# A change to a kernel

A Trainium2 kernel in raw Bass. Each change is traced through the code before it is run; then its result is given, and at the end why.

## The inputs

From the reference program:

~~~python
kernel_name = 'mk_vit_tower_postln_d1_tok_img768_r4_ded6db'
~~~

The reference program's inputs, by name, type and shape:

~~~text
x: float32 [64, 3, 224, 224]
L0_tok_Wp: float32 [192, 768]
L0_tok_bp: float32 [192]
L0_attn_bias: float32 []
L0_attn_Wq: float32 [192, 192]
L0_attn_bq: float32 [192]
L0_attn_Wk: float32 [192, 192]
L0_attn_bk: float32 [192]
L0_attn_Wv: float32 [192, 192]
L0_attn_bv: float32 [192]
L0_attn_Wo: float32 [192, 192]
L0_attn_bo: float32 [192]
L0_ffn_slots: float32 [64, 192]
L0_ffn_scale: float32 [64]
L0_ffn_fc1_weight: float32 [64, 192, 768]
L0_ffn_fc1_bias: float32 [64, 768]
L0_ffn_fc2_weight: float32 [64, 768, 192]
L0_ffn_fc2_bias: float32 [64, 192]
L0_ffn_norm_weight: float32 [192]
~~~

## The kernel

This version passes the check below. Parts that the changes do not touch are left out, as marked.

~~~python
from contextlib import ExitStack
from collections import namedtuple
import concourse.bass as bass
from concourse import mybir
F32 = mybir.dt.float32
BF16 = mybir.dt.bfloat16
ALU = mybir.AluOpType
ACT = mybir.ActivationFunctionType
AX_X = mybir.AxisListType.X
NB, NTOK, D = 64, 196, 192
PATCH = 768
HEADS, HD = 12, 16
NS, F = 64, 768
TT = 2
TP = NTOK // TT
KT = 2
KP = D // KT
# ... lines 18 to 23 left out
PARTS = 3
# ... lines 25 to 28 left out
SBUF_WORDS = 53200
NPAIR = NS // 2
At = namedtuple("At", "n half par")
def nxt(b):
    return At(b.n + 1, b.half + b.par % 2, (b.par + 1) % 2)
def prv(b):
    return At(b.n - 1, b.half - 1 + b.par % 2, (b.par + 1) % 2)
def at(n):
    return At(n, n // 2, n % 2)
def later(b, n):
# ... lines 39 to 46 stand in the diff
LOWEST = -3.4028234e38
Ringed = namedtuple("Ringed", "n half par turn ring")
def ringed(i, u):
    return Ringed(RING * i + u, 2 * i + u // 2, u % 2, i + u // RING, u % RING)
class Step:
    def __init__(self, i, u):
        self.i, self.u = i, u
    def has(self, lag):
        return not isinstance(self.i, int) or 0 <= RING * self.i + self.u - lag < NPAIR
    def back(self, lag):
        return ringed(self.i, self.u - lag)
def route(engine, step):
    for n in range(-1, 2 * RING):
        step(Step(n // RING, n % RING))
    with engine.Fori(2, NPAIR // RING - 1) as i:
        for u in range(RING):
            step(Step(i, u))
    for u in range(RING + 4):
        step(Step(NPAIR // RING - 1, u))
class Layout:
    def __init__(self, arena, start):
        self.arena, self.at = arena, start
    def take(self, parts, *dims):
# ... lines 70 to 72 left out
        ap = self.arena[0:parts, self.at:self.at + size]
# ... lines 74 to 80 left out
    def take_bf16(self, parts, *dims):
# ... lines 82 to 86 left out
        return self.take(parts, size // 2).bitcast(BF16).rearrange(
            f"p ({' '.join(names)}) -> p {' '.join(names)}", **kw)
def vit_tower(nc, x, wp, bp, attn_bias, wqk, bqk, wv, bv, wo, bo, slots, scale, w1, w2, b2,
              norm_w, norm_c, ident_d, out):
    qk_dram = nc.dram_tensor("qk_parts", (2, MT, PARTS, 128, NTOK), BF16, kind="Internal").ap()
    lc_dram = nc.dram_tensor("logit_coefficients", (NB, NTOK), F32, kind="Internal").ap()
    y2_dram = nc.dram_tensor("slot_outputs", (NPAIR, 2, NB, D), F32, kind="Internal").ap()
    with ExitStack() as ctx:
        def sem(name):
            return ctx.enter_context(nc.semaphore(name))
        arena = ctx.enter_context(nc.sbuf_tensor("arena", [128, SBUF_WORDS], F32))
        psum = ctx.enter_context(nc.psum_tensor("psum", [128, 8 * BANK], F32))
        def bank(i, n=1):
# ... lines 100 to 104 left out
        bp_c = keep.take(128, 2)
        nw_c = keep.take(KP, KT)
        bqk_c = keep.take(128, MT)
        slwT = keep.take(KP, KT, NS)
# ... lines 109 to 117 left out
        y_words, c_words, w_words = KT * NB * NS, NPAIR * NTOK, 2 * KT * F + 2 * FK * D
        big_at = SBUF_WORDS - (y_words + c_words + 2 * w_words)
        big = Layout(arena, big_at)
        comb = big.take(128, NPAIR, NTOK)
        yT = big.take(KP, KT, NB, NS)
        w_at = big.at
        w1_s, w2_s = [], []
        for _ in range(2):
            w1_s.append(big.take(KP + 1, 2, 2, KT, F // 2))
            w2_s.append(big.take(128, 2, FK, D))
        assert tab.at <= big_at
        p1 = Layout(arena, big_at)
        xs = [p1.take(128, PK, NTOK) for _ in range(2)]
        wp_s = p1.take(128, PK, D)
        wqk_s = p1.take(KP, KT, MT * 128)
        wv_s = p1.take(KP, KT, D)
        wo_s = p1.take(128, 2, D)
        hT = [p1.take(KP, KT, NTOK) for _ in range(2)]
        parts = [p1.take_bf16(128, n, PARTS, NTOK) for n in (2, 1)]
        rest = [p1.take(128, n, NTOK) for n in (2, 1)]
        stacks = [[p1.take_bf16(STACK, HEADS, NTOK) for _ in range(2)] for _ in range(2)]
        vz = [p1.take(TP, TT, PAIRS * 4, HD) for _ in range(2)]
        sig = p1.take(TP, PAIRS, 2, TT, NTOK)
        aT = p1.take(128, 2, NTOK)
# ... lines 142 to 152 left out
        hT2 = [p2.take(KP, 2, KT, NTOK) for _ in range(2)]
        lcb = [p2.take(128, NTOK) for _ in range(2)]
        zs = [p2.take(128, NTOK) for _ in range(2)]
        pt = [p2.take(128, NTOK) for _ in range(2)]
# ... lines 157 to 164 left out
        yst = [p3.take(KP + 1, KT, 2, NB) for _ in range(2)]
# ... lines 166 to 170 left out
        cst = [p4.take(128, NTOK) for _ in range(RING)]
# ... lines 172 to 178 left out
        ps_av, ps_x, ps_y, ps_z = bank(4), bank(5), bank(6), bank(7)
        def tiles(b, p, n):
            return b[0:p, 0:2 * n].rearrange("p (t n) -> p t n", t=2)
        const_in = sem("const_in")
        x_in = [sem("x_in0"), sem("x_in1")]
        (tok_done, hT_ready, qk01_done, qk2_done, qk01_high, qk2_high, qk01_rest, qk2_rest, qk01_mid, qk2_mid, qk01_parts,
         qk2_parts, v_done, v_ready, tr_done,
         hb_ready, sc_done, sig_done, av_done, aT_ready, o_done, r_ready, st_ready, mv_ready, u_ready,
         ss_ready, kept) = (sem(n) for n in (
             "tok_done", "hT_ready", "qk01_done", "qk2_done", "qk01_high", "qk2_high", "qk01_rest", "qk2_rest", "qk01_mid",
# ... lines 189 to 195 stand in the diff
            "tables_dve", "tables_act", "slT_done", "slwT_ready"))
        lcT_done, lcT_ready, lc_out = sem("lcT_done"), sem("lcT_ready"), sem("lc_out")
        lc_in = [sem("lc_in0"), sem("lc_in1")]
        h1_ready = [sem("h1_ready0"), sem("h1_ready1")]
        (h1_kept, hT2_done, hT2_ready, lg_done, zs_ready, nmt_ready, zr_done, mx_ready, zm_ready,
         ez_ready, sm_ready, rc_ready, en_ready, pt_ready, rzt_ready, pn_ready, d_done, dr_ready, e_done,
         comb_ready, y_done, ys_ready, yT_done, yT_ready) = (sem(n) for n in (
             "h1_kept", "hT2_done", "hT2_ready", "lg_done", "zs_ready", "nmt_ready", "zr_done",
             "mx_ready", "zm_ready", "ez_ready", "sm_ready", "rc_ready", "en_ready", "pt_ready",
             "rzt_ready", "pn_ready", "d_done", "dr_ready", "e_done", "comb_ready", "y_done", "ys_ready",
             "yT_done", "yT_ready"))
        w1_in = [[sem(f"w1_in{q}_{half}") for half in range(2)] for q in range(2)]
        w2_in = [[sem(f"w2_in{q}_{half}") for half in range(2)] for q in range(2)]
        b2_in, y2_biased = sem("b2_in"), sem("y2_biased")
        (yst_ready, ones_set, fc1_half, fc1_done, hid_ready, hidT_done, hidT_ready, fc2_half, fc2_done,
         y2_ready) = (sem(n) for n in (
             "yst_ready", "ones_set", "fc1_half", "fc1_done", "hid_ready", "hidT_done", "hidT_ready",
             "fc2_half", "fc2_done", "y2_ready"))
        y2_out = [sem("y2_out0"), sem("y2_out1")]
        y2_in = [sem(f"y2_in{u}") for u in range(RING)]
        (cst_ready, cm_done, rf_ready, st4_ready, mv4_ready, sd4_ready, rs4_ready, nm4_ready, ob_ready) = (
            sem(n) for n in ("cst_ready", "cm_done", "rf_ready", "st4_ready", "mv4_ready", "sd4_ready",
                             "rs4_ready", "nm4_ready", "ob_ready"))
        out_done = [sem(f"out_done{u}") for u in range(RING)]
        consts = [
            (wp_s, wp), (bp_c, bp), (wqk_s, wqk), (bqk_c, bqk),
# ... lines 222 to 225 left out
        for tile, row in ((bv_b, bv), (bo_b, bo), (nw_b, norm_w)):
            for t in range(TT):
                consts.append((tile[:, t, :], row.rearrange("(a d) -> a d", a=1).to_broadcast([TP, D])))
        CONSTS = 16 * len(consts)
# ... lines 230 to 232 left out
        def _(sp):
# ... lines 234 to 237 left out
            def restack(b, fresh=False):
                for w, made in ((0, qk01_parts), (1, qk2_parts)):
                    if w == 0 and not fresh:
                        sp.wait_ge(stack_in[b.par], 16 * 2 * len(Q_STACK) * b.half)
                    sp.wait_ge(made, b.n + 1)
                    sp.dma_start(qk_dram[b.par, (0, 2)[w]:(2, MT)[w]].rearrange("m c p n -> p (m c) n"),
                                 parts[w].rearrange("p m c n -> p (m c) n")).then_inc(parts_out[w], 16)
                if not fresh:
# ... lines 246 to 248 left out
                for w, order in ((0, Q_STACK), (1, K_STACK)):
                    src = qk_dram[b.par].rearrange("m c (w f h) n -> c w f m (h n)", w=2, f=HD)
                    for i, part in enumerate(order):
                        sp.dma_start(stacks[w][b.par][HD * i:HD * (i + 1)].rearrange("p (m h) n -> p m (h n)", m=MT),
                                     src[part, w]).then_inc(stack_in[b.par], 16)
            for n in range(2):
                sp.dma_start(xs[n], x[n]).then_inc(x_in[n], 16)
                for tile, src in (consts[0:4] if n == 0 else consts[4:]):
                    sp.dma_start(tile, src).then_inc(const_in, 16)
            def step(b, more=True, fresh=False):
                if more:
                    load_x(nxt(nxt(b)))
                restack(b, fresh)
            step(at(0), fresh=True)
            step(at(1), fresh=True)
            with sp.Fori(1, NB // 2 - 1) as i:
                step(At(2 * i, i, 0))
                step(At(2 * i + 1, i, 1))
            step(at(NB - 2), more=False)
            step(at(NB - 1), more=False)
            def load_w1(j):
                for half, used in enumerate((fc1_half, fc1_done)):
                    if later(j, 2):
                        sp.wait_ge(used, j.n - 1)
                    sp.dma_start(w1_s[j.par][:, half].rearrange("p s k f -> p s (k f)"),
                                 w1[bass.ds(2 * j.n, 2), half].rearrange("s p k f -> p s (k f)")
                                 ).then_inc(w1_in[j.par][half], 16)
            def load_w2(j):
                for half, used in enumerate((fc2_half, fc2_done)):
                    if later(j, 2):
                        sp.wait_ge(used, j.n - 1)
                    ks = slice(half * (FK // 2), (half + 1) * (FK // 2))
                    sp.dma_start(w2_s[j.par][:, :, ks, :].rearrange("p s k d -> p s (k d)"),
                                 w2[bass.ds(2 * j.n, 2), :, ks, :].rearrange("s p k d -> p s (k d)")
                                 ).then_inc(w2_in[j.par][half], 16)
# ... lines 284 to 287 left out
            def load_lc(p):
                if later(p, 2):
                    sp.wait_ge(zs_ready, p.n - 1)
                for u in range(2):
                    sp.dma_start(lcb[p.par][NS * u:NS * u + NS, :],
                                 lc_dram[bass.ds(2 * p.n + u, 1), :].to_broadcast([NS, NTOK])
# ... lines 294 to 301 left out
            with sp.Fori(1, NPAIR // 2) as i:
                load_lc(At(2 * i, i, 0))
                load_lc(At(2 * i + 1, i, 1))
# ... lines 305 to 311 left out
            def step(j, w1_too=True):
                ahead = nxt(nxt(j))
                if w1_too:
                    load_w1(nxt(ahead))
                load_w2(ahead)
                store_y2(j)
            with sp.Fori(0, NPAIR // 2 - 2) as i:
                step(At(2 * i, i, 0))
                step(At(2 * i + 1, i, 1))
            step(at(NPAIR - 4))
            step(at(NPAIR - 3), w1_too=False)
# ... lines 323 to 328 left out
            def load_y2(i):
                if later(i, RING):
# ... lines 331 to 337 left out
            with sp.Fori(1, NPAIR // RING) as i:
# ... lines 339 to 342 left out
        @block.tensor
        def _(pe):
            mm, tr = nc.tensor.matmul, nc.tensor.transpose
            def tok(b, part):
                if part == 0:
                    if b.par == 0:
                        for landed in x_in:
                            pe.wait_ge(landed, 16 * (b.half + 1))
                    if later(b, 2):
                        pe.wait_ge(v_ready, b.n)
                    elif b.n == 1:
                        pe.wait_ge(hT_ready, 1)
                if b.par == 0 and part == 0:
                    for k in range(PK):
                        for u in range(2):
                            mm(ps_x[64 * u:64 * u + 64, NTOK:2 * NTOK], wp_s[:, k, 128:D], xs[u][:, k, :],
                               start=k == 0, stop=k == PK - 1)
                ks = range(PK) if b.par == 0 else range(part * (PK // 2), (part + 1) * (PK // 2))
                if b.par == 1 or part == 1:
                    for k in ks:
                        last = mm(ps_x[:, 0:NTOK], wp_s[:, k, 0:128], xs[b.par][:, k, :],
                                  start=k == 0, stop=k == PK - 1)
                if part == 1:
                    last.then_inc(tok_done, 1)
            def qk_tiles(b, tiles_in, bankap, done):
                for i, m in enumerate(tiles_in):
                    for k in range(KT):
                        last = mm(bankap[:, i * NTOK:(i + 1) * NTOK], wqk_s[:, k, m * 128:(m + 1) * 128],
                                  hT[b.par][:, k, :], start=k == 0, stop=k == KT - 1)
                last.then_inc(done, 1)
            def qk01(b):
                pe.wait_ge(hT_ready, b.n + 1)
                if later(b, 3):
                    pe.wait_ge(r_ready, b.n - 2)
                elif b.n == 1:
                    pe.wait_ge(qk01_rest, 1)
                qk_tiles(b, (0, 1), ps_y, qk01_done)
            def qk2(b):
                if later(b, 2):
                    pe.wait_ge(hb_ready, b.n)
                elif b.n == 1:
                    pe.wait_ge(qk2_rest, 1)
                qk_tiles(b, (2,), ps_z, qk2_done)
            def by_token(lhs, w, bankap, done):
                o = tiles(bankap, TP, D)
                for t in range(TT):
                    for k in range(KT):
                        last = mm(o[:, t, :], lhs[:, k, t * TP:(t + 1) * TP], w[:, k, :],
                                  start=k == 0, stop=k == KT - 1)
# ... lines 392 to 397 stand in the diff
            def h_transposed1(b):
                pe.wait_ge(qk2_rest, max(b.n + 1, 2) if isinstance(b.n, int) else b.n + 1)
                if not later(b, 2) and b.n == 1:
                    pe.wait_ge(hb_ready, 1)
                o = tiles(ps_z, TP, D)
                for t in range(TT):
                    for k in range(KT):
                        last = tr(o[:, t, k * KP:(k + 1) * KP], hT[b.par][:, k, t * TP:(t + 1) * TP],
                                  ident[0:KP, 0:KP])
                last.then_inc(tr_done, 1)
            def scores(b, g, first=False):
                if g == 0:
                    pe.wait_ge(stack_in[b.par], 16 * 2 * len(Q_STACK) * (b.half + 1))
                if not (first and g < 2):
                    pe.wait_ge(sig_done, 6 * b.n + g - 1)
                q_st, k_st = stacks[0][b.par], stacks[1][b.par]
                for a in range(2):
                    h = 2 * g + a
                    for t in range(TT):
                        last = mm(ps_sc[g % 2][0:TP, a, t * NTOK:(t + 1) * NTOK],
                                  k_st[:, h, t * TP:(t + 1) * TP], q_st[:, h, :],
                                  start=True, stop=True)
                last.then_inc(sc_done, 1)
            def attend(b, half, first=False):
                pe.wait_ge(sig_done, 6 * b.n + (4, 6)[half])
                if half == 0:
                    pe.wait_ge(v_ready, b.n + 1)
                    if not first:
                        pe.wait_ge(aT_ready, b.n)
                def strip(c, g, a, t, start, stop):
                    vt = vz[b.par][:, t, 4 * g + 2 * a:4 * g + 2 * a + 2, :]
                    return mm(ps_av[32 * c:32 * c + 32, half * NTOK:(half + 1) * NTOK],
                              vt.rearrange("p a f -> p (a f)"), sig[:, g, a, t, :], start=start, stop=stop)
                if half == 0:
                    for a in range(2):
                        for t in range(TT):
                            for c in range(STRIPS):
                                last = strip(c, c, a, t, a == 0 and t == 0, a == 1 and t == TT - 1)
                else:
                    for t in range(TT):
                        for c in range(STRIPS):
                            last = strip(c, STRIPS + c // 2, c % 2, t, t == 0, t == TT - 1)
                last.then_inc(av_done, 1)
            def o_proj(b):
                pe.wait_ge(aT_ready, b.n + 1)
                pe.wait_ge(qk01_rest, min(b.n + 3, NB) if isinstance(b.n, int) else b.n + 3)
                by_token(aT, wo_s, ps_y, o_done)
            def step(b, first=False, project_next=True, value_next=True):
                ahead = nxt(nxt(b))
                scores(b, 0, first)
                if not first:
                    attend(prv(b), 1)
                if value_next:
                    values(nxt(b))
                scores(b, 1, first)
                if value_next:
                    h_transposed1(nxt(b))
                if project_next:
                    tok(ahead, 0)
                scores(b, 2)
                if project_next:
                    tok(ahead, 1)
                scores(b, 3)
                if not first:
                    o_proj(prv(b))
                scores(b, 4)
                attend(b, 0, first)
                if project_next:
                    qk01(ahead)
                scores(b, 5)
                if project_next:
                    qk2(ahead)
            pe.wait_ge(const_in, CONSTS)
            for n in range(2):
                for part in range(2):
                    tok(at(n), part)
                qk01(at(n))
                qk2(at(n))
            values(at(0))
            h_transposed1(at(0))
            step(at(0), first=True)
            with pe.Fori(0, NB // 2 - 2) as i:
                step(At(2 * i + 1, i, 1))
                step(At(2 * i + 2, i + 1, 0))
            step(at(NB - 3))
            step(at(NB - 2), project_next=False)
            step(at(NB - 1), project_next=False, value_next=False)
            attend(at(NB - 1), 1)
            o_proj(at(NB - 1))
            pe.wait_ge(r_ready, NB)
# ... lines 488 to 491 left out
            for k in range(KT):
                last = tr(ps_y[0:KP, k * NS:(k + 1) * NS], slot_sq[:, k * KP:(k + 1) * KP], ident[0:NS, 0:NS])
            last.then_inc(slT_done, 1)
            pe.wait_ge(slwT_ready, 1)
            def h_transposed(p):
                for s in h1_ready:
                    pe.wait_ge(s, p.n + 1)
                if later(p, 1):
                    pe.wait_ge(hT2_ready, p.n)
                for u in range(2):
                    o = tiles(bank(u), KP, NTOK)
                    for k in range(KT):
                        for t in range(TT):
                            last = tr(o[:, k, t * TP:(t + 1) * TP], h1s[p.ring][:, u, t, k * KP:(k + 1) * KP],
                                      ident[0:TP, 0:TP])
                last.then_inc(hT2_done, 1)
            def logits(p):
                pe.wait_ge(hT2_ready, p.n + 1)
                if later(p, 1):
                    pe.wait_ge(zs_ready, p.n)
                for k in range(KT):
                    for u in range(2):
                        last = mm(bank(2)[NS * u:NS * u + NS, 0:NTOK], slwT[:, k, :], hT2[p.par][:, u, k, :],
                                  start=k == 0, stop=k == KT - 1)
                last.then_inc(lg_done, 1)
            def logit_rows(p):
                pe.wait_ge(zs_ready, p.n + 1)
                if later(p, 1):
# ... lines 520 to 523 left out
            def weights_transposed(p):
                pe.wait_ge(pn_ready, p.n + 1)
                if later(p, 1):
# ... lines 527 to 531 left out
                if later(p, 1):
# ... lines 533 to 536 left out
            def slot_inputs(p):
                pe.wait_ge(dr_ready, p.n + 1)
                if later(p, 1):
# ... lines 540 to 545 left out
            def y_transposed(p):
                pe.wait_ge(ys_ready, p.n + 1)
                if later(p, 1):
                    pe.wait_ge(yT_ready, p.n)
                for k in range(KT):
                    last = tr(bank(7)[0:KP, 2 * NS * k:2 * NS * (k + 1)], ys[p.par][:, k * KP:(k + 1) * KP], ident)
# ... lines 552 to 561 left out
            def fc1(j, fresh=False):
                pe.wait_ge(yst_ready, j.n + 1)
                if not fresh:
                    pe.wait_ge(hid_ready, j.n - 1)
                for half in range(2):
                    pe.wait_ge(w1_in[j.par][half], 16 * (j.half + 1))
                    for k in range(KT):
                        K = KP + 1 if k == KT - 1 else KP
                        for s in range(2):
                            last = mm(bank(2 * j.par + half)[64 * s:64 * s + 64, 0:F // 2],
                                      yst[j.par][0:K, k, s, :],
                                      w1_s[j.par][0:K, half, s, k, :],
                                      start=k == 0, stop=k == KT - 1)
                    last.then_inc((fc1_half, fc1_done)[half], 1)
            def hidden_transposed(j):
                pe.wait_ge(hid_ready, j.n + 1)
                if later(j, 1):
# ... lines 579 to 582 left out
            def fc2(j):
                pe.wait_ge(hidT_ready, j.n + 1)
                if later(j, 1):
                    pe.wait_ge(y2_ready, j.n)
                for half in range(2):
                    pe.wait_ge(w2_in[j.par][half], 16 * (j.half + 1))
                    for k in range(half * (FK // 2), (half + 1) * (FK // 2)):
# ... lines 590 to 592 left out
                    last.then_inc((fc2_half, fc2_done)[half], 1)
            def expert(j, last=False, fresh=False):
                hidden_transposed(j)
                if not last:
                    fc1(nxt(j), fresh)
                fc2(j)
            fc1(at(0), fresh=True)
            expert(at(0), fresh=True)
            with pe.Fori(0, NPAIR // 2 - 1) as i:
                expert(At(2 * i + 1, i, 1))
                expert(At(2 * i + 2, i + 1, 0))
            expert(at(NPAIR - 1), last=True)
            def combine(i):
                pe.wait_ge(y2_biased, i.n + 1)
                pe.wait_ge(cst_ready, i.n + 1)
                if later(i, RING):
# ... lines 609 to 619 left out
            with pe.Fori(1, NPAIR // RING) as i:
# ... lines 621 to 623 left out
        def _(act):
            fn = nc.scalar.activation
            def sigmoid(b, g, first=False):
                act.wait_ge(sc_done, 6 * b.n + g + 1)
                if not first:
                    act.wait_ge(av_done, 2 * b.n + g // STRIPS - 1)
                fn(sig[:, g].rearrange("p a t n -> p a (t n)"), ps_sc[g % 2][0:TP, :, 0:TT * NTOK],
                   ACT.Sigmoid, bias=abias, scale=float(D) ** -0.5).then_inc(sig_done, 1)
            def h_out(b):
# ... lines 633 to 645 stand in the diff
                    act.wait_ge(parts_out[w], 16 * b.n)
                for i in range((2, 1)[w]):
                    m = 2 * w + i
                    last = fn(parts[w][:, i, 0, :], (ps_y, ps_z)[w][:, i * NTOK:(i + 1) * NTOK],
                              ACT.Identity, bias=bqk_c[:, m:m + 1])
                last.then_inc((qk01_high, qk2_high)[w], 1)
            def step(b, first=False, project_next=True):
                ahead = nxt(nxt(b))
                for g in range(3):
                    sigmoid(b, g, first)
# ... lines 656 to 661 stand in the diff
                sigmoid(b, 5, first)
                if project_next:
                    high_part(ahead, 1)
# ... lines 665 to 670 stand in the diff
            with act.Fori(0, NB // 2 - 2) as i:
                step(At(2 * i + 1, i, 1))
                step(At(2 * i + 2, i + 1, 0))
            step(at(NB - 3))
            step(at(NB - 2), project_next=False)
            step(at(NB - 1), project_next=False)
            act.wait_ge(tables_dve, 1)
            fn(lcoef, tmp, ACT.Sqrt).then_inc(tables_act, 1)
            act.wait_ge(tables_dve, 2)
            fn(slot_s[:, 1:2], slot_s[:, 0:1], ACT.Sqrt).then_inc(tables_act, 1)
            act.wait_ge(tables_dve, 7)
            fn(lcoef, tmp, ACT.Sqrt).then_inc(tables_act, 1)
            fn(ssu, ssu, ACT.Sqrt).then_inc(tables_act, 1)
            def normalise(p):
                if later(p, 4):
                    act.wait_ge(y_done, p.n - 3)
                    act.wait_ge(h1_kept, p.n - 3)
                for t in range(TT):
                    row = bass.ds(4 * p.n + t, 1)
                    last = fn(h1s[p.ring][:, 0, t, :], res[:, row, :].rearrange("p a d -> p (a d)"),
                              ACT.Identity, bias=nmr[:, row], scale=rstd[:, row])
                last.then_inc(h1_ready[0], 1)
            def hT2_out(p):
                act.wait_ge(hT2_done, p.n + 1)
                if later(p, 2):
                    act.wait_ge(lg_done, p.n - 1)
                fn(hT2[p.par].rearrange("p u k n -> p u (k n)"),
                   bank(0, 2).rearrange("p (u n) -> p u n", u=2)[0:KP, :, 0:KT * NTOK],
                   ACT.Identity).then_inc(hT2_ready, 1)
            def exp_slots(p):
                act.wait_ge(zm_ready, p.n + 1)
                fn(ez[p.par], ez[p.par], ACT.Exp).then_inc(ez_ready, 1)
            def exp_tokens(p):
                act.wait_ge(nmt_ready, p.n + 1)
                if later(p, 2):
                    act.wait_ge(d_done, p.n - 1)
                fn(pt[p.par], zs[p.par], ACT.Exp, bias=nmt[p.par], accum_out=zt[p.par]).then_inc(pt_ready, 1)
            def comb_out(p):
                act.wait_ge(e_done, p.n + 1)
                fn(comb[:, bass.ds(p.n, 1), :].rearrange("p a n -> p (a n)"),
                   bank(5)[:, 0:NTOK], ACT.Copy).then_inc(comb_ready, 1)
            def y_out(p):
                act.wait_ge(y_done, p.n + 1)
                if later(p, 2):
                    act.wait_ge(yT_done, p.n - 1)
                fn(ys[p.par], bank(6)[:, 0:D], ACT.Copy).then_inc(ys_ready, 1)
            def yT_out(p):
                act.wait_ge(yT_done, p.n + 1)
                for k in range(KT):
                    last = fn(yT[:, k, bass.ds(2 * p.n, 2), :].rearrange("p u s -> p (u s)"),
                              bank(7)[0:KP, 2 * NS * k:2 * NS * (k + 1)], ACT.Copy, scale=nw_c[:, k:k + 1])
# ... lines 722 to 729 left out
            def gelu(j):
                act.wait_ge(fc1_done, j.n + 1)
                if later(j, 1):
                    act.wait_ge(hidT_done, j.n)
                fn(hid.rearrange("p (h f) -> p h f", h=2),
# ... lines 735 to 737 left out
            with act.Fori(0, NPAIR // 2 - 1) as i:
                gelu(At(2 * i + 1, i, 1))
                gelu(At(2 * i + 2, i + 1, 0))
            gelu(at(NPAIR - 1))
            def root(i):
                act.wait_ge(mv4_ready, i.n + 1)
                fn(sd4[i.ring], mv4[i.ring][:, :, 1], ACT.Sqrt, bias=eps_c).then_inc(sd4_ready, 1)
            def final(i):
                act.wait_ge(nm4_ready, i.n + 1)
                if later(i, RING):
                    act.wait_ge(out_done[i.ring], 16 * i.turn)
                for t in range(4):
                    last = fn(ob[i.ring][:, t, :], rf[i.ring][:, t, :], ACT.Identity,
                              bias=nm4[i.ring][:, t:t + 1], scale=rs4[i.ring][:, t:t + 1])
# ... lines 752 to 758 left out
            with act.Fori(1, NPAIR // RING - 1) as i:
# ... lines 760 to 767 left out
        def _(pool):
            copy = nc.gpsimd.tensor_copy
            nc.gpsimd.memset(eps_c, EPS)
            for v in vz:
                last = nc.gpsimd.memset(v, 0.0)
            last.then_inc(vz_zero, 1)
            def keep_rows(b):
                pool.wait_ge(r_ready, b.n + 1)
                copy(res[:, bass.ds(2 * b.n, 2), :], rt[b.par]).then_inc(kept, 1)
                pool.wait_ge(mv_ready, b.n + 1)
# ... lines 778 to 802 stand in the diff
                        pool.wait_ge(s, RING * i + u + 1)
                    copy(res[:, bass.ds(2 * TT * (RING * i + u), 2 * TT), :],
                         h1s[u].rearrange("p u t d -> p (u t) d")).then_inc(h1_kept, 1)
            pool.wait_ge(yT_ready, NPAIR)
            pool.wait_ge(comb_ready, NPAIR)
            pool.wait_ge(h1_kept, NPAIR)
            for n, y in enumerate(yst):
                nc.gpsimd.memset(y[KP:KP + 1], 1.0).then_inc(ones_set, 1)
                pool.wait_ge(ones_set, n + 1)
            def stage_y(j, fresh=False):
                if not fresh:
                    pool.wait_ge(fc1_done, j.n - 1)
                for k in range(KT):
                    last = copy(yst[j.par][0:KP, k], yT[:, k, :, bass.ds(2 * j.n, 2)].rearrange("p b s -> p s b"))
# ... lines 817 to 819 left out
            with pool.Fori(1, NPAIR // 2) as i:
                stage_y(At(2 * i, i, 0))
                stage_y(At(2 * i + 1, i, 1))
            def stage_c(i):
                if later(i, RING):
                    pool.wait_ge(cm_done, i.n - RING + 1)
                copy(cst[i.ring], comb[:, bass.ds(i.n, 1), :].rearrange("p a n -> p (a n)")).then_inc(cst_ready, 1)
# ... lines 827 to 833 left out
            with pool.Fori(1, NPAIR // RING) as i:
# ... lines 835 to 837 left out
        def _(dve):
            v = nc.vector
            def rests(b, w):
                done, ready = (qk01_high, qk2_high)[w], (qk01_rest, qk2_rest)[w]
                dve.wait_ge(done, b.n + 1)
                if later(b, 1):
                    dve.wait_ge((qk01_parts, qk2_parts)[w], b.n)
                for i in range((2, 1)[w]):
                    m = 2 * w + i
                    last = v.scalar_tensor_tensor(out=rest[w][:, i, :],
                                                  in0=(ps_y, ps_z)[w][:, i * NTOK:(i + 1) * NTOK],
# ... lines 849 to 856 stand in the diff
                dve.wait_ge(v_done, b.n + 1)
                if later(b, 2):
                    dve.wait_ge(av_done, 2 * b.n - 2)
                dst = vz[b.par].rearrange("p t (g a) f -> p (t g) a f", a=4)[:, :, 0:4:3, :]
                v.tensor_tensor(dst, ps_x[0:TP, 0:TT * D].rearrange("p (g a f) -> p g a f", a=2, f=HD),
                                bv_b.rearrange("p t (g a f) -> p (t g) a f", a=2, f=HD),
                                ALU.add).then_inc(v_ready, 1)
            def h_rows(b):
                dve.wait_ge(tr_done, b.n + 1)
                v.tensor_tensor(hb[b.par], tiles(ps_z, TP, D), bo_b, ALU.add).then_inc(hb_ready, 1)
            def attention_out(b, first=False):
                dve.wait_ge(av_done, 2 * b.n + 2)
# ... lines 869 to 880 stand in the diff
                last.then_inc(st_ready, 1)
                apart(dve, vz_zero, 1)
                dve.wait_ge(st_ready, b.n + 1)
                for t in range(TT):
                    last = v.bn_aggr(mvt[b.par][:, t, :], st[:, t, :])
                last.then_inc(mv_ready, 1)
                dve.wait_ge(mv_ready, b.n + 1)
                for t in range(TT):
                    last = v.scalar_tensor_tensor(out=ut[:, t, :], in0=rt[b.par][:, t, :],
                                                  scalar=mvt[b.par][:, t, 0:1], in1=nw_b[:, t, :],
                                                  op0=ALU.subtract, op1=ALU.mult)
                last.then_inc(u_ready, 1)
                dve.wait_ge(u_ready, b.n + 1)
                for t in range(TT):
                    last = v.tensor_tensor_reduce(out=ut[:, t, :], in0=ut[:, t, :], in1=ut[:, t, :], scale=1.0,
                                                  scalar=0.0, op0=ALU.mult, op1=ALU.add,
                                                  accum_out=sst[b.par][:, t:t + 1])
                last.then_inc(ss_ready, 1)
                dve.wait_ge(ss_ready, b.n + 1)
            def step(b, first=False, early=False, project_next=True, value_next=True):
                if not first:
                    attention_out(prv(b), first=early and b.n == 1)
# ... lines 903 to 924 stand in the diff
            step(at(1), early=True)
            step(at(2), early=True)
            with dve.Fori(1, NB // 2 - 2) as i:
                step(At(2 * i + 1, i, 1))
                step(At(2 * i + 2, i + 1, 0))
            step(at(NB - 3))
# ... lines 931 to 936 stand in the diff
                made[0] += 1
                ins.then_inc(tables_dve, 1)
                dve.wait_ge(tables_dve, made[0])
            def rooted(n):
                dve.wait_ge(tables_act, n)
            dve.wait_ge(kept, 3 * NB)
            table(v.tensor_scalar(tmp, mv[:, :, 1], EPS, None, ALU.add))
            table(v.tensor_tensor_reduce(out=slot_sq, in0=slot_rows, in1=slot_rows, scale=1.0, scalar=0.0,
                                         op0=ALU.mult, op1=ALU.add, accum_out=slot_s[:, 0:1]))
# ... lines 946 to 968 left out
            for k in range(KT):
                last = v.tensor_scalar(slwT[:, k, :], ps_y[0:KP, k * NS:(k + 1) * NS], nw_c[:, k:k + 1], None,
                                       ALU.mult)
            last.then_inc(slwT_ready, 1)
            def normalise(p):
                if later(p, 4):
# ... lines 975 to 981 left out
            def logits_waits(p):
                dve.wait_ge(lg_done, p.n + 1)
                dve.wait_ge(lc_in[p.par], 32 * p.half + 32)
                if later(p, 2):
                    dve.wait_ge(zr_done, p.n - 1)
                    dve.wait_ge(pt_ready, p.n - 1)
            def logits_out(p):
                v.tensor_tensor_reduce(out=zs[p.par], in0=bank(2)[:, 0:NTOK], in1=lcb[p.par], scale=1.0,
# ... lines 990 to 993 left out
            def slot_max(p):
# ... lines 995 to 998 left out
                if later(p, 2):
# ... lines 1000 to 1018 left out
            def dispatch_rows(p):
                dve.wait_ge(d_done, p.n + 1)
                if later(p, 2):
# ... lines 1022 to 1033 left out
            def hidden_out(j):
                dve.wait_ge(hidT_done, j.n + 1)
                if later(j, 1):
# ... lines 1037 to 1039 left out
            def y2_rows(j, fresh=False):
                dve.wait_ge(fc2_done, j.n + 1)
                if not fresh:
                    dve.wait_ge(y2_out[j.par], 16 * j.half)
                v.tensor_copy(y2o[j.par], bank(6)[:, 0:D]).then_inc(y2_ready, 1)
            def expert(j, fresh=False):
                hidden_out(j)
                y2_rows(j, fresh)
            expert(at(0), True)
            expert(at(1), True)
            with dve.Fori(1, NPAIR // 2) as i:
                expert(At(2 * i, i, 0))
                expert(At(2 * i + 1, i, 1))
            def pair(i, first=False, last=False):
                if not last:
                    dve.wait_ge(cm_done, i.n + 1)
                    if later(i, RING):
# ... lines 1057 to 1061 left out
                if not first:
# ... lines 1063 to 1070 left out
                if not first:
# ... lines 1072 to 1074 left out
                if not last:
                    apart(dve, vz_zero, 1)
# ... lines 1077 to 1081 left out
            for u in range(RING):
                pair(ringed(0, u), first=u == 0)
            with dve.Fori(1, NPAIR // RING) as i:
# ... lines 1085 to 1087 left out
def kernel(**inputs):
# ... lines 1089 to 1093 left out
    def rows(w, tiles):
        return w.reshape(tiles, w.shape[0] // tiles, -1).transpose(1, 0, 2)
    def by_head(w):
        return w.reshape(-1, MT, 1, HPT, HD).transpose(0, 1, 2, 4, 3)
    w1 = a["L0_ffn_fc1_weight"].reshape(NS, KT, KP, 2, F // 2)
    b1 = np.zeros((NS, 2, 1, KT, F // 2), w1.dtype)
    b1[:, :, 0, KT - 1] = a["L0_ffn_fc1_bias"].reshape(NS, 2, F // 2)
    turned = np.r_[0:KP, D - (128 - KP):D, KP:D - (128 - KP)]
# ... lines 1102 to 1105 left out
    arrays = {
        "x": x.reshape(NB, PK, 128, NTOK).transpose(0, 2, 1, 3),
# ... lines 1108 to 1124 left out
        "norm_c": a["L0_ffn_norm_weight"].reshape(KT, KP).T,
# ... lines 1126 to 1129 left out
    for name, arr in arrays.items():
        arr = np.ascontiguousarray(arr)
        feeds[f"in_{name}"] = arr
        aps.append(nc.dram_tensor(f"in_{name}", arr.shape, mybir.dt.from_np(arr.dtype), kind="ExternalInput").ap())
    out = nc.dram_tensor("out", (NB, NTOK, D), F32, kind="ExternalOutput").ap()
# ... lines 1135 to 1137 left out
~~~

## The check

Each version is built for the chip and then run in the instruction-level simulator with its race detector on. The run must end, and the outputs must be finite and agree with the reference within bounds. A version can fail by a data race, a semaphore race, a deadlock, NaN or inf, wrong values, a read of memory that it has not written, or a refusal by the build. The simulator fills memory that was never written with NaN and refuses most reads of bytes that still belong to an earlier tile.

## Change 1, to the kernel above

~~~diff
--- before.py
+++ after.py
@@ -39,8 +39,6 @@
     return not isinstance(b.n, int) or b.n >= n
 def apart(engine, done, value):
     engine.wait_ge(done, value)
-def count(engine, value):
-    return value if isinstance(value, int) else engine.to_reg(value)
 SLOTS_AT = 16
 LCOEF_AT = 13
 RING = 4
@@ -189,7 +187,7 @@
              "qk2_mid", "qk01_parts", "qk2_parts", "v_done",
              "v_ready", "tr_done", "hb_ready", "sc_done", "sig_done", "av_done", "aT_ready", "o_done",
              "r_ready", "st_ready", "mv_ready", "u_ready", "ss_ready", "kept"))
-        vz_zero = sem("vz_zero")
+        vz_zero, next_ready = sem("vz_zero"), sem("next_ready")
         parts_out = [sem("qk01_parts_out"), sem("qk2_parts_out")]
         stack_in = [sem("stack_in0"), sem("stack_in1")]
         tables_dve, tables_act, slT_done, slwT_ready = (sem(n) for n in (
@@ -392,6 +390,8 @@
                 last.then_inc(done, 1)
             def values(b):
                 pe.wait_ge(hT_ready, max(b.n + 1, 2) if isinstance(b.n, int) else b.n + 1)
+                if b.par == 0:
+                    pe.wait_ge(next_ready, b.half + 1)
                 if not later(b, 2) and b.n == 1:
                     pe.wait_ge(v_ready, 1)
                 by_token(hT[b.par], wv_s, ps_x, v_done)
@@ -633,13 +633,16 @@
                 act.wait_ge(tok_done, b.n + 1)
                 if later(b, 2):
                     act.wait_ge(tr_done, b.n)
-                moves = [(b.par, slice(0, KP), 0, slice(0, KP), 0), (b.par, slice(64, KP), 1, slice(KP, 128), 0)]
+                moves = [(slice(0, KP), 0, slice(0, KP), 0), (slice(64, KP), 1, slice(KP, 128), 0)]
                 if b.par == 0:
-                    moves += [(u, slice(0, 64), 1, slice(64 * u, 64 * u + 64), 1) for u in range(2)]
-                for image, dst, tile, src, part in moves:
-                    last = fn(hT[image][dst, tile, :], ps_x[src, part * NTOK:(part + 1) * NTOK], ACT.Identity,
+                    moves.append((slice(0, 64), 1, slice(0, 64), 1))
+                for dst, tile, src, part in moves:
+                    last = fn(hT[b.par][dst, tile, :], ps_x[src, part * NTOK:(part + 1) * NTOK], ACT.Identity,
                               bias=bp_c[src, part:part + 1])
                 last.then_inc(hT_ready, 1)
+            def next_h_out(b):
+                fn(hT[1][0:64, 1, :], ps_x[64:128, NTOK:2 * NTOK], ACT.Identity,
+                   bias=bp_c[64:128, 1:2]).then_inc(next_ready, 1)
             def high_part(b, w):
                 act.wait_ge((qk01_done, qk2_done)[w], b.n + 1)
                 if later(b, 1):
@@ -656,6 +659,8 @@
                 if project_next:
                     h_out(ahead)
                 sigmoid(b, 3, first)
+                if project_next and ahead.par == 0:
+                    next_h_out(ahead)
                 sigmoid(b, 4, first)
                 if project_next:
                     high_part(ahead, 0)
@@ -665,6 +670,8 @@
             act.wait_ge(const_in, CONSTS)
             for n in range(2):
                 h_out(at(n))
+                if n == 0:
+                    next_h_out(at(n))
                 high_part(at(n), 0)
                 high_part(at(n), 1)
             step(at(0), first=True)
@@ -778,25 +785,9 @@
                 copy(mv[:, bass.ds(2 * b.n, 2), :], mvt[b.par]).then_inc(kept, 1)
                 pool.wait_ge(ss_ready, b.n + 1)
                 copy(ssu[:, bass.ds(2 * b.n, 2)], sst[b.par]).then_inc(kept, 1)
-            def middle_part(b):
-                made_n = count(pool, b.n + 1)
-                for w, (rests, mid) in enumerate(((qk01_rest, qk01_mid), (qk2_rest, qk2_mid))):
-                    apart(pool, const_in, CONSTS)
-                    pool.wait_ge(rests, made_n)
-                    copy(parts[w][:, :, 1, :], rest[w]).then_inc(mid, 1)
-            for n in range(2):
-                middle_part(at(n))
-            middle_part(at(2))
-            with pool.Fori(1, NB // 2 - 1) as i:
-                for b in (At(2 * i, i, 0), At(2 * i + 1, i, 1)):
-                    keep_rows(prv(prv(b)))
-                    middle_part(nxt(b))
-            for b in (at(NB - 2), at(NB - 1)):
-                keep_rows(prv(prv(b)))
-                if b.n < NB - 1:
-                    middle_part(nxt(b))
-            keep_rows(at(NB - 2))
-            keep_rows(at(NB - 1))
+            with pool.Fori(0, NB // 2) as i:
+                keep_rows(At(2 * i, i, 0))
+                keep_rows(At(2 * i + 1, i, 1))
             with pool.Fori(0, NPAIR // RING) as i:
                 for u in range(RING):
                     for s in h1_ready:
@@ -849,8 +840,11 @@
                                                   scalar=bqk_c[:, m:m + 1], in1=parts[w][:, i, 0, :],
                                                   op0=ALU.add, op1=ALU.subtract)
                 last.then_inc(ready, 1)
-            def low_part(b, w):
-                dve.wait_ge((qk01_mid, qk2_mid)[w], b.n + 1)
+            def lower_parts(b, w):
+                mid = (qk01_mid, qk2_mid)[w]
+                dve.wait_ge((qk01_rest, qk2_rest)[w], b.n + 1)
+                v.tensor_copy(parts[w][:, :, 1, :], rest[w]).then_inc(mid, 1)
+                dve.wait_ge(mid, b.n + 1)
                 v.tensor_tensor(parts[w][:, :, 2, :], rest[w], parts[w][:, :, 1, :], ALU.subtract
                                 ).then_inc((qk01_parts, qk2_parts)[w], 1)
             def v_out(b):
@@ -869,12 +863,13 @@
                 if not first:
                     dve.wait_ge(o_done, b.n)
                 v.tensor_copy(aT, tiles(ps_av, 128, NTOK)).then_inc(aT_ready, 1)
-            def finish(b, early=False):
+            def residual(b, early=False):
                 dve.wait_ge(o_done, b.n + 1)
                 dve.wait_ge(hb_ready, b.n + 1)
                 if not early:
                     dve.wait_ge(kept, 3 * b.n - 3)
                 v.tensor_tensor(rt[b.par], tiles(ps_y, TP, D), hb[b.par], ALU.add).then_inc(r_ready, 1)
+            def finish(b):
                 dve.wait_ge(r_ready, b.n + 1)
                 for t in range(TT):
                     last = v.bn_stats(st[:, t, :], rt[b.par][:, t, :])
@@ -903,22 +898,22 @@
                 if value_next:
                     v_out(nxt(b))
                 if not first:
-                    finish(prv(b), early=early)
+                    residual(prv(b), early=early)
                 if value_next:
                     h_rows(nxt(b))
+                if not first:
+                    finish(prv(b))
                 if project_next:
                     ahead = nxt(nxt(b))
                     for w in range(2):
                         rests(ahead, w)
-                    for w in range(2):
-                        low_part(ahead, w)
+                        lower_parts(ahead, w)
             dve.wait_ge(const_in, CONSTS)
             dve.wait_ge(vz_zero, 1)
             for n in range(2):
-                rests(at(n), 0)
-                rests(at(n), 1)
-                low_part(at(n), 0)
-                low_part(at(n), 1)
+                for w in range(2):
+                    rests(at(n), w)
+                    lower_parts(at(n), w)
             v_out(at(0))
             h_rows(at(0))
             step(at(0), first=True)
@@ -931,6 +926,7 @@
             step(at(NB - 2), project_next=False)
             step(at(NB - 1), project_next=False, value_next=False)
             attention_out(at(NB - 1))
+            residual(at(NB - 1))
             finish(at(NB - 1))
             made = [0]
             def table(ins):
~~~

### Trace

1. The hunks, in diff order.
 - `count` is removed.
 - Semaphore `next_ready` is added.
 - PE `values(b)` gains, for even b, a wait on `next_ready` of `b.half + 1`.
 - ACT `h_out` loses the move of `ps_x[64:128, NTOK:2*NTOK]` into `hT[1][0:64, 1, :]`. `next_h_out` does it after the `hT_ready` increment.
 - ACT `step` calls `next_h_out(ahead)` after `sigmoid(b, 3)` for even ahead. The prologue calls it after `h_out(at(0))`.
 - Pool loses `middle_part`, and its loop runs `keep_rows` only.
 - DVE `lower_parts` makes the middle part and the low part.
 - DVE `finish` is split into `residual` and `finish`, with `h_rows` between them. The prologue and the tail follow.

2. `count` and the Pool loop. The printed uses of `count` are all in the removed `middle_part`; left-out lines cannot be judged. `Fori(0, NB // 2)` calls `keep_rows` for b = 0 to 63, three `kept` increments each, 192 in all. `dve.wait_ge(kept, 3 * NB)` asks for 192. `residual(b)` asks for 3b-3: for b = 2 that is 3 (image 0 kept), for b = 63 it is 186 (images 0 to 61). The double buffers `rt`, `mvt` and `sst` are therefore free before reuse. The `apart` wait on `const_in` leaves Pool, but `keep_rows` reads only DVE results, and those follow DVE's own `const_in` wait. The counts agree.

3. Middle part on DVE. Who protects `parts[w][:, :, 1, :]` against the outgoing DMA of the previous image? ACT `high_part` waits `act.wait_ge(parts_out[w], 16 * b.n)` before raising the high semaphore, and `rests` waits for that high semaphore. `lower_parts` then waits for `ready`, copies, increments `mid`, waits `mid >= b.n + 1`, and subtracts. `rests(b, w)` waits for the parts semaphore at b.n before overwriting `rest[w]`. The Trainium skill's VectorE page says a same-engine read after write needs a semaphore; both such reads have one. The copy is SBUF to SBUF, legal on VectorE, float32 to bf16 as Pool did it. Closed.

4. Could the new DVE order stop the prologue? DVE runs rests(0,0), lower(0,0), rests(0,1), lower(0,1). ACT produces high(0,0) and high(0,1) without waiting on DVE for image 0. PE `qk2(at(1))` waits `qk2_rest >= 1`, which rests(0,1) gives, and `qk01(at(1))` waits `qk01_rest >= 1`. SP stores w = 0 and then w = 1 in the same order. For image 1, ACT waits `parts_out` 16, which needs only image 0's parts. No cycle.

5. Steady DVE order. In step b, `residual(prv(b))` waits `o_done >= b`, produced by `o_proj(prv(b))` after `scores(b, 3)`. The scores need sigmoids of step b. ACT's `h_out(ahead)` needs `tok_done` and `tr_done`, both produced by PE before `scores(b, 3)`. PE's `tok(ahead, 0)` waits `v_ready >= b+2`, given by `v_out(nxt(b))` before `residual`. No cycle.

6. `h_rows(nxt(b))` now writes `hb[nxt.par]` directly behind `residual(prv(b))`, which reads the same parity. For b = 1 this is residual of image 0 reading `hb[0]`, then rows of image 2 writing `hb[0]`. Previously the `r_ready` wait in `finish` stood between them. Is the write-after-read safe? The skill's VectorE page calls the queue strict FIFO and says a next operation does not start until the pipe empties; its measured hazard is the read after write. That supports order here, though the separate completion wait has gone. `rt` is read only after `r_ready`. A small doubt remains.

7. `hT[1]` upper tile. `next_h_out(ahead)` writes `hT[1][0:64, 1, :]` after `h_out(ahead)` waited `tr_done >= ahead.n`, so the last odd image's transpose reads are done. PE reads it for image ahead+1 after `hT_ready >= ahead.n + 2`, incremented by a later ACT instruction in the FIFO. The only separate doubt is the bank `ps_x`.

8. `next_ready` in the loop. For ahead = 2 (step 0), PE writes `ps_x` in `tok(2, 0/1)`, ACT reads it in `next_h_out(2)`, and PE next touches the bank in `values(at(2))`, which waits `next_ready >= 2`; the prologue gave 1 and this call gives 2. `tok(3)` comes later on PE. Middle: image 30 waits for 16, produced by calls for 0, 2, ..., 30. Last: ahead = 62 gives 32, and `values(at(62))` asks for 32. The producer follows `sigmoid(b, 3)`, whose scores precede that `values` on PE. The loop is ordered.

9. The prologue. PE order is tok(0,0), tok(0,1), qk01(0), qk2(0), tok(1,0), tok(1,1). ACT order is h_out(0), raising `hT_ready` to 1, then next_h_out(0), reading `ps_x[64:128, 196:392]` and raising `next_ready` to 1. `tok(at(1), 0)` has only `elif b.n == 1: pe.wait_ge(hT_ready, 1)`. Its matmuls write `ps_x[:, 0:NTOK]`, columns 0 to 195 of bank 5, all four quadrants. Does any earlier PE wait include `next_ready`? qk01(0) waits `hT_ready >= 1`, and qk2(0) has none that applies. The first `next_ready` wait is in `values(at(0))`, after both toks. Nothing orders the matmuls of tok(1) with ACT's read.

10. Does the column split protect it? The words are disjoint, so values stay intact by bytes. The skill's PSUM page says TensorE writing and ScalarE reading one bank and 32-partition quadrant at once is a collision even on disjoint columns, and must be guarded by bank and quadrant. Partitions 64 to 127 are shared. Six projection matmuls of qk01(0) and qk2(0) lie between, so in practice ACT likely finishes first; that is timing, not order. The old code had this read before `hT_ready` rose.

11. Weighing. Counts, deadlock and values close. The unordered access in step 9 is on every schedule a missing order on one bank, though a detector that looks at bytes or actual overlap would let it by. The hb reuse is weaker. The forecast is a PSUM bank race between `next_h_out(at(0))` and `tok(at(1), 0)`, with real chance of a pass.

Verdict before the run: it fails with a data race (chance of passing: 42 in 100).

### Result

The version failed with a data race.

~~~text
PsumBankConflict: PSUM bank conflict (core 0): PE WRITE(psum) and the earlier Activation READ(psum) both use PSUM bank 5, partitions 64-95, and nothing orders them: the earlier instruction is Activation instruction #4 and engine PE is only synchronized with Activation instructions through #3.
Prior Instruction I-2052 : ACT Activation out=[dt.float32@arena_set+33612:[[53200, 64], [1, 196]]] in=[dt.float32@psum_set+264900:[[4096, 64], [1, 196]], dt.float32@arena_set+3429507:[[53200, 64], [1, 1]], 1, 0] func=ActivationFunctionType.Identity  update:S[next_ready]++1
Current Instruction I-531 :  PE Matmult wait:S[hT_ready]>=1 out=[dt.float32@psum_set+2560:[[4096, 128], [1, 196]]] in=[dt.float32@arena_set+29160:[[53200, 128], [1, 196]], dt.float32@arena_set+30336:[[53200, 128], [1, 128]]] start_tensor_calc=True stop_tensor_calc=False tile_size=(128, 128) tile_position=(0, 0) 
~~~

## Trying a fix

Step 9 found this fault, and step 10 why disjoint columns do not help. Activation instruction #4 is `next_h_out(at(0))`; PE's `hT_ready` >= 1 covers only Activation through #3. The conflict is bank 5, partitions 64-95, at the first matmul of `tok(at(1), 0)`, so that call needs a wait on `next_ready`.

~~~diff
--- before.py
+++ after.py
@@ -351,4 +351,5 @@
                     elif b.n == 1:
                         pe.wait_ge(hT_ready, 1)
+                        pe.wait_ge(next_ready, 1)
                 if b.par == 0 and part == 0:
                     for k in range(PK):
~~~

`next_h_out(at(0))` raises `next_ready` to 1 after its read and needs from PE only `tok(at(0), 0)` and `tok(at(0), 1)`, so the wait orders the bank without a cycle. The next increment belongs to image 2, whose `tok` follows this wait on PE. Later odd images come behind the wait in `values`. What remains is a fault hidden so far, chiefly the rewrite of `hb` behind `residual` on the same engine; a pass is more likely. Chance of passing: 83 in 100.

The patched version failed with a data race.

~~~text
RaceCondition: Single-core race (core 0)
WRITE(arena) without proper synchronization with prior op READ(arena) which is DVE instruction #28, but this WRITE is only synchronized with DVE instructions through #27.
Prior Instruction I-3403 : DVE TensorTensor wait:S[hb_ready]>=1 out=[dt.float32@arena_set+48534:[[53200, 98], [1, 384]]] in=[dt.float32@psum_set+3072:[[4096, 98], [1, 384]], dt.float32@arena_set+46614:[[53200, 98], [1, 384]]] op=AluOpType.add  update:S[r_ready]++1
Current Instruction I-3405 : DVE TensorTensor wait:S[tr_done]>=3 out=[dt.float32@arena_set+46614:[[53200, 98], [1, 384]]] in=[dt.float32@psum_set+3584:[[4096, 98], [1, 384]], dt.float32@arena_set+47766:[[53200, 98], [1, 384]]] op=AluOpType.add  update:S[hb_ready]++1
~~~

### A second try, on top of the first

The first fault is gone: the bank 5 conflict no longer appears, and a second fault that it hid now shows, the doubt of step 6. DVE instruction #28 is `residual(at(0))`, which reads `hb[0]` and raises `r_ready`. The current write, waiting `tr_done` >= 3, is `h_rows(at(2))`, which rewrites `hb[0]`. DVE has waited only through #27. The change put `h_rows(nxt(b))` between `residual` and `finish`, so the wait on `r_ready` that opens `finish` now comes after the rewrite. The repair has to make the rewrite wait for the completed read of image b-2, whose count is b.n - 1. A wait in `h_rows` does that for every image from 2 on and keeps the new order. The printed DVE rewrites of `rest`, `rt`, `ut`, `st` and `parts` already follow waits.

~~~diff
--- before.py
+++ after.py
@@ -859,4 +859,6 @@
             def h_rows(b):
                 dve.wait_ge(tr_done, b.n + 1)
+                if later(b, 2):
+                    dve.wait_ge(r_ready, b.n - 1)
                 v.tensor_tensor(hb[b.par], tiles(ps_z, TP, D), bo_b, ALU.add).then_inc(hb_ready, 1)
             def attention_out(b, first=False):
~~~

In step b the rows are of image b+1 and the wait asks for `r_ready` >= b, which `residual(prv(b))`, just before on DVE, gives. Step 1 asks for 1, and step 62 asks for 62. The producer never needs these rows, so no cycle arises, and later increments come behind the wait on the same engine. A third hidden fault remains possible, but the buffers and banks of the reordered work recount cleanly, so a pass is likely. Chance of passing: 90 in 100.

The patched version passed the check.

The passing run confirms both waits together; it was not run on a chip. The patch cures both missing orders and keeps the change, with `h_rows` still ahead of `finish`. It gives up the overlap of `next_h_out(at(0))` with `tok(at(1), 0)` in the prologue, and `h_rows` now waits for the completion of `residual`. The printed lines show no other place to mend.

## Why change 1 failed

Two rules decide the case. The first is the one that step 10 cites: a TensorE write and a ScalarE read of one PSUM bank and quadrant need an order even on disjoint columns. Before the change this read came ahead of the `hT_ready` increment, which PE waits for. If the two overlapped on a chip, it could raise `PSUM_COLLISION` and return wrong reads; with the matmuls of `qk01(at(0))` and `qk2(at(0))` between, whether they would overlap was not tried.

The second rule is the check's: a DVE write over bytes that an earlier DVE instruction reads must follow a wait or an explicit drain that covers the completion of that read. Queue position alone was not accepted. Before the change `dve.wait_ge(r_ready, b.n + 1)` at the head of the old second part of `finish` ran before `h_rows` of a later image, so it covered every reuse of `hb`. The read is issued first on the same engine, and whether a chip would ever spoil `hb` without the wait was not tried; for this reuse the run shows only what the check demands.

The trace in hindsight. The forecast was right, and by the real cause of the first message. Steps 9 and 10 decided it. The result settles the doubt in step 11 that a detector "would let it by": the check reported the disjoint columns.

Step 6 found the second fault but left it as "a small doubt", and step 11 called the `hb` reuse "weaker". The run after the first try shows that the check objects to exactly that reuse. Step 6 also leans on a misplaced citation: the strict FIFO is stated on the TensorE and PSUM pages, and the VectorE page that it names adds that a next operation that is not held starts earlier. Its support for the order is therefore weaker than it says. The patched version closes the reuse with the wait in `h_rows`. Step 2 set aside left-out uses of `count`; the build and the passing run raised no objection there.

To carry over. When a PSUM read is moved past a semaphore increment to a semaphore of its own, list every later access of that bank and quadrant by another engine, prologue included, and check that each is ordered after the read, by its own wait on the new semaphore or by a wait that already stands before it, whatever columns it touches. When work is moved ahead of a wait, check also which buffer reuse on the same engine that wait was covering.
